# A change to a kernel

A Trainium2 kernel in raw Bass. Each change is traced through the code before it is run; then its result is given, and at the end why.

## The inputs

From the reference program:

~~~python
kernel_name = 'mk_flamingo_gated_d2_seqx_r8_975eb1'
~~~

The reference program's inputs, by name, type and shape:

~~~text
x: float32 [8, 128, 128]
ctx_1024: float32 [8, 128, 128]
g_xattn: float32 [2]
g_ffn: float32 [2]
L0_xattn_w_q: float32 [128, 128]
L0_xattn_b_q: float32 [128]
L0_xattn_w_k: float32 [128, 128]
L0_xattn_b_k: float32 [128]
L0_xattn_w_v: float32 [128, 128]
L0_xattn_b_v: float32 [128]
L0_xattn_w_o: float32 [128, 128]
L0_xattn_b_o: float32 [128]
L0_ffn_w_gate: float32 [512, 128]
L0_ffn_w_up: float32 [512, 128]
L0_ffn_w_down: float32 [128, 512]
L1_xattn_Wq: float32 [128, 128]
L1_xattn_bq: float32 [128]
L1_xattn_Wk: float32 [128, 128]
L1_xattn_bk: float32 [128]
L1_xattn_Wv: float32 [128, 128]
L1_xattn_bv: float32 [128]
L1_xattn_Wo: float32 [128, 128]
L1_xattn_bo: float32 [128]
L1_ffn_Wg: float32 [16, 128]
L1_ffn_We_gate: float32 [16, 64, 128]
L1_ffn_We_up: float32 [16, 64, 128]
L1_ffn_We_down: float32 [16, 128, 64]
L1_ffn_Ws_gate: float32 [256, 128]
L1_ffn_Ws_up: float32 [256, 128]
L1_ffn_Ws_down: float32 [128, 256]
L1_ffn_Wsg: float32 [1, 128]
~~~

## The kernel

This version passes the check below. Parts that the changes do not touch are left out, as marked.

~~~python
from contextlib import ExitStack
import numpy as np
import concourse.bass as bass
from concourse import mybir
F32 = mybir.dt.float32
BF16 = mybir.dt.bfloat16
ALU = mybir.AluOpType
ACT = mybir.ActivationFunctionType
AX = mybir.AxisListType
B, S, D = 8, 128, 128
# ... lines 11 to 18 stand in the diff
NE, HID, SHARED = 16, 64, 256
NR = NE + 1
NC = (NE * HID + SHARED) // 128
SCALE = float(DK) ** -0.5
EPS = 1e-5
# ... lines 24 to 33 stand in the diff
def build(nc, x, ctxT, aw, fw, lw, sel, ew, out):
    es = ExitStack()
    with es:
        def sb(name, shape, dt=F32):
            return es.enter_context(nc.sbuf_tensor(name, shape, dt))
        def sem(name):
            return es.enter_context(nc.semaphore(name))
        bank = [es.enter_context(nc.psum_tensor(f"bank{i}", [128, 512], F32)) for i in range(8)]
        x_all = sb("x_all", [128, B * D])
        cT = sb("cT", [128, B * S])
        a = sb("a", [128, A_COLS])
        ones_sq = sb("ones_sq", [128, 128])
        maskb = sb("maskb", [128, 128], BF16)
        identb = sb("identb", [128, 128], BF16)
        fws = sb("fws", [128, 3 * INNER])
        lws = sb("lws", [128, L_COLS])
        sels = sb("sels", [3 * NR, NC * 128], BF16)
        ews = sb("ews", [128, NC * 3 * 128 + NR])
        tg = sb("tg", [128, 4])
        stats = sb("stats", [128, B * 6])
        mv = sb("mv", [128, B * 2])
        ve = sb("ve", [128, B])
# ... lines 56 to 71 stand in the diff
        pT = sb("pT", [128, 2, W])
# ... lines 73 to 79 stand in the diff
        fmean = sb("fmean", [128, 3])
        fclip = sb("fclip", [128, 3])
        fscale = sb("fscale", [128, 3])
        fdown = sb("fdown", [128, 1])
        fq32 = sb("fq32", [128, 3 * INNER])
        fq = sb("fq", [128, 3, INNER], BF16)
# ... lines 86 to 91 left out
        f_xqT = sb("f_xqT", [128, B * S], BF16)
        f_sil = kxf[:, 2 * B * D:3 * B * D].rearrange("p (u n) -> p u n", u=2)
        f_h = kxf[:, 3 * B * D:4 * B * D].rearrange("p (u n) -> p u n", u=2)
        f_ah = sb("f_ah", [128, B, 4])
# ... lines 96 to 102 stand in the diff
        s3 = rest1[:, 2:4, :]
        p3, pT3 = sx[:, 0:2, :], sx[:, 2:4, :]
        pn3 = pr[:, 0:2, :]
        m3 = sb("m3", [128, 2, HALF * H])
        l3 = sb("l3", [128, 2, HALF * H])
        n4 = sb("n4", [128, 2, W])
        nT4 = sb("nT4", [128, 2, W])
# ... lines 110 to 120 left out
        whi = sb("whi", [128, B, 3, NR], BF16)
        wr1 = sb("wr1", [128, B, NR])
        wT = sb("wT", [3 * NR, B * S], BF16)
# ... lines 124 to 144 stand in the diff
            return bank[6 if n >= HALF else 6 + n % 2]
        XSTEPS = 4
# ... lines 147 to 154 stand in the diff
            for s in range(2):
                sp.wait_ge(sm["e_res"], s + 1)
                sp.dma_start(out[:, s * W:(s + 1) * W], x_all[:, s * W:(s + 1) * W]).then_inc(sm["stored"], 16)
            sp.wait_ge(sm["stored"], 32)
        @block.gpsimd
        def _(pool):
            nc.gpsimd.memset(identb[:, :], 0.0).then_inc(sm["ident_ok"], 1)
            nc.gpsimd.memset(maskb[:, :], 0.0).then_inc(sm["ident_ok"], 1)
            pool.wait_ge(sm["ident_ok"], 2)
            nc.gpsimd.affine_select(out=identb[:, :], in_=identb[:, :], compare_op=ALU.not_equal, fill=1.0,
                                    base=0, pattern=[[-1, 128]], channel_multiplier=1).then_inc(sm["ident_ok"], 1)
            nc.gpsimd.affine_select(out=maskb[:, :], in_=maskb[:, :], compare_op=ALU.is_ge, fill=MASKED,
                                    base=0, pattern=[[-1, 128]], channel_multiplier=1).then_inc(sm["ident_ok"], 1)
            nc.gpsimd.memset(ones_sq[:, :], 1.0).then_inc(sm["const_ok"], 1)
            nc.gpsimd.memset(mhalf[:, :], -0.5).then_inc(sm["const_ok"], 1)
            nc.gpsimd.memset(top2[:, :, :], 3e38).then_inc(sm["const_ok"], 1)
            pool.wait_ge(sm["const_ok"], 3)
            def rstd_of(r, s):
                hs = slice(s * HALF, (s + 1) * HALF)
                pool.wait_ge(sm[f"ln_mv{s}"], HALF * (r + 1))
                nc.gpsimd.tensor_scalar(ve[:, hs], mv[:, :].rearrange("p (b t) -> p b t", t=2)[:, hs, 1], EPS, None,
# ... lines 176 to 187 stand in the diff
                                    x_all[:, :].rearrange("p (b d) -> p b d", d=D),
                                    gbo[:, :].unsqueeze(1).to_broadcast([128, B, D]), ALU.add).then_inc(sm["x_bo"], 1)
            pool.wait_ge(sm["w_scale"], 1)
            for m in range(3):
                nc.gpsimd.tensor_scalar(fq32[:, bass.ts(m, INNER)], fws[:, bass.ts(m, INNER)], fscale[:, m:m + 1],
                                        MAGIC, ALU.mult, ALU.add).then_inc(sm["w_r32"], 1)
            for m in range(3):
                pool.wait_ge(sm["w_r32"], m + 1)
                nc.gpsimd.tensor_scalar(fq32[:, bass.ts(m, INNER)], fq32[:, bass.ts(m, INNER)], MAGIC, 1.0,
                                        ALU.subtract, ALU.min).then_inc(sm["w_clipd"], 1)
            for m in range(3):
# ... lines 199 to 204 stand in the diff
            for b in range(HALF, B):
                last = nc.gpsimd.tensor_scalar(tok(f_xn, b), tok(x_all, b), mv[:, 2 * b:2 * b + 1], rstd[:, b:b + 1],
                                               ALU.subtract, ALU.mult)
            last.then_inc(sm["f_xn1"], 1)
            pool.wait_ge(sm["gbo3_ok"], 1)
            def bias_into_x(s):
                pool.wait_ge(sm["n3r"], s + 1)
                xs = x_all[:, s * W:(s + 1) * W].rearrange("p (b d) -> p b d", d=D)
                nc.gpsimd.tensor_tensor(xs, xs, gbo3[:, :].unsqueeze(1).to_broadcast([128, HALF, D]),
                                        ALU.add).then_inc(sm["x_bo3"], 1)
            for s in range(2):
                rstd_of(2, s)
                bias_into_x(s)
                rstd_of(3, s)
# ... lines 219 to 265 stand in the diff
            def vo_copy(s):
                act.wait_ge(sm["vop"], s + 1)
# ... lines 268 to 281 stand in the diff
                    kq_copy(0)
                pT_copy(2)
                if not last:
                    exp(n + 1, 1)
# ... lines 286 to 305 stand in the diff
            attn(B - 1, False, True)
            def xqT_copy(s):
                act.wait_ge(sm["f_xqTp"], s + 1)
                nc.scalar.activation(f_xqT[:, s * W:(s + 1) * W], bank[5 * (1 - s)][:, :].bitcast(BF16)[:, 0:W],
                                     ACT.Copy).then_inc(sm["f_xqTs"], 1)
            def silu(n):
                u = n % 2
                act.wait_ge(sm["f_gp"], n + 1)
                nc.scalar.activation(f_sil[:, u, :], bank[1 + u][:, :], ACT.Silu,
                                     scale=f_deq[:, 0, bass.ds(n, 1)]).then_inc(sm["f_silr"], 1)
            def hidden_scale(n):
                u = n % 2
                act.wait_ge(sm["f_hstep"], STEPS2 * n + 3)
                nc.scalar.activation(f_ht[:, u, :], f_h[:, u, :], ACT.Identity,
                                     scale=f_ah[:, n, 2:3]).then_inc(sm["f_htr"], 1)
            def hT_copy(n):
                u = n % 2
                act.wait_ge(sm["f_hTp"], n + 1)
                nc.scalar.activation(f_hqT[:, u, :], bank[5][:, :].bitcast(BF16)[:, 0:INNER],
                                     ACT.Copy).then_inc(sm["f_hTs"], 1)
            def xT3_copy(s):
                act.wait_ge(sm["t3p"], s + 1)
                nc.scalar.activation(nT3[:, s, :], bank[7][:, :], ACT.Copy).then_inc(sm["t3s"], 1)
            def exp3(s):
                act.wait_ge(sm["s3r"], s + 1)
                nc.scalar.activation(p3[:, s, :], s3[:, s, :], ACT.Exp, scale=SCALE).then_inc(sm["p3r"], 1)
            def pT3_copy(s):
                act.wait_ge(sm["pt3p"], s + 1)
                nc.scalar.activation(pT3[:, s, :], bank[7][:, :], ACT.Copy).then_inc(sm["pt3s"], 1)
            def xT4_copy(s):
                act.wait_ge(sm["t4p"], s + 1)
                nc.scalar.activation(nT4[:, s, :], bank[5 + 2 * s][:, :], ACT.Copy).then_inc(sm["t4s"], 1)
            def logits_copy(s):
                act.wait_ge(sm["lgp"], s + 1)
                nc.scalar.activation(lg[:, s * HALF:(s + 1) * HALF, :],
                                     bank[5 + 2 * s][:, 0:HALF * NR].rearrange("p (b e) -> p b e", e=NR),
                                     ACT.Copy).then_inc(sm["lgs"], 1)
# ... lines 343 to 346 left out
            def wT_copy(s):
                act.wait_ge(sm["wTp"], s + 1)
                nc.scalar.activation(wT[:, s * W:(s + 1) * W], bank[5 + 2 * s][:, :].bitcast(BF16)[0:3 * NR, 0:W],
                                     ACT.Copy).then_inc(sm["wTs"], 1)
# ... lines 351 to 386 left out
            for k in range(2 * NC):
# ... lines 388 to 403 left out
                elif k == 9:
                    wT_copy(1)
        @block.vector
        def _(dve):
# ... lines 408 to 412 left out
            def wait_rstd(r, s):
                dve.wait_ge(sm[f"ln_mv{s}"], HALF * (r + 1))
                dve.wait_ge(sm[f"ln_rstd{s}"], r + 1)
# ... lines 416 to 423 stand in the diff
            def normalize_half(s):
                wait_rstd(0, s)
                for b in range(HALF):
                    last = normalize(xn[:, s, b * D:(b + 1) * D], HALF * s + b)
# ... lines 428 to 478 stand in the diff
                V.bn_stats(tok(stats, n, 6), tok(x_all, n)).then_inc(sm[f"ln_stats{s}"], 1)
            def attn(n, before, before2, half=0):
                def top(j):
                    dve.wait_ge(sm["a_S"], 4 * n + j + 1)
                    V.tensor_reduce(mx[:, j, :], bank[j][:, :].rearrange("p (h k) -> p h k", h=4), AX.X,
                                    ALU.max).then_inc(sm["a_mx"], 1)
                def sub(j):
                    dve.wait_ge(sm["a_mx"], 4 * n + j + 1)
                    if before:
                        dve.wait_ge(sm["a_exp"], 4 * n + j - 3)
                    V.tensor_tensor(sx[:, j, :].rearrange("p (h k) -> p h k", h=4),
                                    bank[j][:, :].rearrange("p (h k) -> p h k", h=4),
                                    mx[:, j, :].unsqueeze(2).to_broadcast([128, 4, S]),
                                    ALU.subtract).then_inc(sm["a_sub"], 1)
# ... lines 493 to 510 stand in the diff
                attn(n, True, True, 0)
            for n in range(HALF + 2, B):
                attn(n, True, True, 1)
            aggregate(1, 0)
            residual(B - 2)
            layer_stats(B - 2, 1)
            def x_normalize(s):
                wait_rstd(1, s)
                for b in range(s * HALF, (s + 1) * HALF):
                    last = normalize(f_xn[:, b * D:(b + 1) * D], b)
                last.then_inc(sm[f"f_xn{s}"], 1)
            def x_quantize(s):
                hs = slice(s * HALF, (s + 1) * HALF)
                at = lambda k: XSTEPS * s + k - 1
# ... lines 525 to 529 left out
                dve.wait_ge(sm["f_xstep"], at(2))
                V.tensor_scalar(f_a[:, 1, hs], f_a[:, 0, hs], QMIN, 1.0 / 127.0, ALU.max, ALU.mult)\
                    .then_inc(sm["f_xstep"], 1)
                dve.wait_ge(sm["f_xstep"], at(3))
                V.reciprocal(f_a[:, 2, hs], f_a[:, 1, hs]).then_inc(sm["f_xstep"], 1)
                V.tensor_scalar(f_deq[:, 0, hs], f_a[:, 1, hs], fclip[:, 0:1], None, ALU.mult).then_inc(sm["f_deqr"], 1)
                V.tensor_scalar(f_deq[:, 1, hs], f_a[:, 1, hs], fclip[:, 1:2], None, ALU.mult).then_inc(sm["f_deqr"], 1)
                dve.wait_ge(sm["f_xstep"], at(4))
                V.tensor_tensor(seqs(f_t), seqs(f_xn), f_a[:, 2, hs].unsqueeze(2).to_broadcast([128, HALF, D]),
                                ALU.mult).then_inc(sm["f_xstep"], 1)
                dve.wait_ge(sm["f_xstep"], at(5))
                V.tensor_scalar(cols(f_xq), cols(f_t), MAGIC, MAGIC, ALU.add, ALU.subtract).then_inc(sm["f_xqr"], 1)
# ... lines 542 to 544 left out
            def hidden_round(n):
                u = n % 2
                dve.wait_ge(sm["f_htr"], n + 1)
                V.tensor_scalar(f_hq[:, u, :], f_ht[:, u, :], MAGIC, MAGIC,
                                ALU.add, ALU.subtract).then_inc(sm["f_hqr"], 1)
            def ffn_residual(n):
                dve.wait_ge(sm["f_yp"], n + 1)
                V.scalar_tensor_tensor(tok(x_all, n), down_bank(n)[:, 0:D], f_ah[:, n, 3:4], tok(x_all, n),
                                       ALU.mult, ALU.add).then_inc(sm["f_res"], 1)
            def ffn_stats(n):
                dve.wait_ge(sm["f_res"], n + 1)
                V.bn_stats(tok(stats, n, 6), tok(x_all, n)).then_inc(sm[f"ln_stats{n // HALF}"], 1)
            def ffn(n, before, before2):
                u = n % 2
                at = lambda k: STEPS2 * n + k
                dve.wait_ge(sm["f_up"], n + 1)
                dve.wait_ge(sm["f_silr"], n + 1)
                V.scalar_tensor_tensor(f_h[:, u, :], bank[3 + u][:, :], f_deq[:, 1, bass.ds(n, 1)], f_sil[:, u, :],
                                       ALU.mult, ALU.mult).then_inc(sm["f_hr"], 1)
# ... lines 564 to 566 left out
                dve.wait_ge(sm["f_hstep"], at(1))
# ... lines 568 to 578 left out
            def layer1_normalize(r, dst, s, done):
                wait_rstd(r, s)
                for b in range(HALF):
                    last = normalize(dst[:, s, b * D:(b + 1) * D], HALF * s + b)
# ... lines 583 to 609 left out
                V.scalar_tensor_tensor(xs, bank[7][:, :], tg[:, 1:2], xs, ALU.mult, ALU.add).then_inc(sm["x3r"], 1)
# ... lines 611 to 698 left out
            for k in range(2 * NC):
# ... lines 700 to 702 left out
                V.tensor_tensor(e_t[:, u, :], e_sil[:, u, :], bank[2 + u][:, :], ALU.mult).then_inc(sm["e_tr"], 1)
# ... lines 704 to 707 left out
                V.tensor_tensor(e_h[:, u, :], e_t[:, u, :], bank[4 + u][:, :], ALU.mult).then_inc(sm["e_hr"], 1)
# ... lines 709 to 712 left out
                elif k == 4:
                    residual3(1)
                elif k == 5:
                    layer1_normalize(3, n4, 1, "n4r")
                elif k == 7:
                    router_pick(1)
                elif k == 8:
                    router_weights(1)
                if k == NC:
                    moe_residual(0)
            moe_residual(1)
# ... lines 724 to 769 stand in the diff
            def scores(n):
                for j in range(NB):
                    rows = slice(32 * j, 32 * j + 32)
                    mm(bank[j][:, :], qT[rows, n * S:(n + 1) * S], km[rows, n, :, :].rearrange("p v t -> p (v t)"),
                       start=False, stop=True).then_inc(sm["a_S"], 1)
            def keys_times_queries(s):
                pe.wait_ge(sm["a_sub"], 4 * B - 3 + s)
                mm(bank[s][:, :], lws[:, L_WQ:L_WQ + D], kb[:, s, :], start=True, stop=True).then_inc(sm["kqp"], 1)
            def values_times_outputs(s):
                pe.wait_ge(sm["a_sub"], 4 * B - 1 + s)
                for b in range(HALF):
                    last = mm(bank[2 + s][:, b * D:(b + 1) * D], vb[:, s, b * S:(b + 1) * S],
                              lws[:, L_WO:L_WO + D], start=True, stop=True)
                last.then_inc(sm["vop"], 1)
# ... lines 784 to 840 stand in the diff
            attn(B - 1, False, True)
            def xq_transposes(s):
                pe.wait_ge(sm["f_xqr"], s + 1)
                for b in range(s * HALF, (s + 1) * HALF):
                    c = b - s * HALF
                    last = nc.tensor.transpose(bank[5 * (1 - s)][:, :].bitcast(BF16)[:, c * S:(c + 1) * S],
                                               f_xq[:, b * D:(b + 1) * D], identb[:, :])
                last.then_inc(sm["f_xqTp"], 1)
            pe.wait_ge(sm["a_Ts"], 4 * B)
            xq_transposes(0)
            def gate_up(n):
# ... lines 852 to 855 left out
                for m, done in enumerate(("f_gp", "f_up")):
                    mm(bank[1 + 2 * m + u][:, :], f_xqT[:, bass.ts(n, S)], fq[:, m, :],
                       start=True, stop=True).then_inc(sm[done], 1)
            def h_transposes(n):
# ... lines 860 to 863 left out
                for c in range(4):
                    last = nc.tensor.transpose(bank[5][:, :].bitcast(BF16)[:, c * S:(c + 1) * S],
                                               f_hq[:, u, c * 128:(c + 1) * 128], identb[:, :])
                last.then_inc(sm["f_hTp"], 1)
            def down(n):
# ... lines 869 to 874 left out
                for c in range(4):
                    last = mm(down_bank(n)[:, 0:D], f_hqT[:, u, c * S:(c + 1) * S], fq[:, 2, c * D:(c + 1) * D],
                              start=(c == 0), stop=(c == 3))
                last.then_inc(sm["f_yp"], 1)
            def each(s, f):
                for b in range(HALF):
                    last = f(b, slice(b * S, (b + 1) * S))
                return last
            def x3_transposes(s):
                pe.wait_ge(sm["n3r"], s + 1)
                each(s, lambda b, c: nc.tensor.transpose(bank[7][:, c], n3[:, s, c], ident)).then_inc(sm["t3p"], 1)
            def scores3_bias(s):
                if s == 1:
                    pe.wait_ge(sm["t3s"], 2)
                mm(bank[7 * s][:, :], lws[:, L_BQ:L_BQ + 128], kb[:, s, :], start=True, stop=False)
            def scores3(s):
                pe.wait_ge(sm["t3s"], s + 1)
                each(s, lambda b, c: mm(bank[7 * s][:, c], nT3[:, s, c], kq[:, s, c],
                                        start=False, stop=(b == HALF - 1))).then_inc(sm["s3p"], 1)
            def p3_transposes(s):
                pe.wait_ge(sm["pn3r"], s + 1)
                each(s, lambda b, c: nc.tensor.transpose(bank[7][:, c], pn3[:, s, c], ident)).then_inc(sm["pt3p"], 1)
            def y3_proj(s):
                pe.wait_ge(sm["pt3s"], s + 1)
                each(s, lambda b, c: mm(bank[7][:, c], pT3[:, s, c], vo[:, s, c],
                                        start=True, stop=True)).then_inc(sm["y3p"], 1)
# ... lines 901 to 933 left out
            def down_proj(k):
                s, c, u = k // NC, k % NC, k % 2
                pe.wait_ge(sm["e_hr"], k + 1)
                for b in range(HALF):
                    last = mm(bank[6 + s][:, b * D:(b + 1) * D], e_h[:, u, b * S:(b + 1) * S], expert(c)[2],
# ... lines 939 to 977 left out
            pe.wait_ge(sm["ld_e"], 16)
# ... lines 979 to 982 left out
            pe.wait_ge(sm["ld_s"], 16)
            spread_weights(0)
            for k in range(2 * NC):
# ... lines 986 to 994 left out
                elif k == 3:
                    y3_proj(1)
                elif k == 5:
                    x4_transposes(1)
                elif k == 6:
                    logits(1)
                elif k == 8:
                    w_transposes(1)
def kernel(**inputs):
    import concourse.bacc as bacc
    import ml_dtypes
# ... lines 1006 to 1011 stand in the diff
        return w.reshape(-1, 128, D).transpose(2, 0, 1)
    def down_chunks(w):
        return w.T.reshape(-1, 128, D).transpose(1, 0, 2)
    x = i["x"].transpose(1, 0, 2).reshape(S, B * D)
# ... lines 1016 to 1025 stand in the diff
    lw = np.concatenate([
        i["L1_xattn_Wq"], i["L1_xattn_Wk"].T, i["L1_xattn_Wv"].T, i["L1_xattn_Wo"].T, sees,
        all_rows(i["L1_xattn_bo"]), np.broadcast_to(i["L1_xattn_bq"].reshape(D, 1), (D, 128)),
        i["L1_xattn_bk"].reshape(D, 1), i["L1_xattn_bv"].reshape(D, 1)], axis=1)
    owner = np.minimum(np.arange(NC * 128) // HID, NE)
    sel = np.tile((np.arange(NR)[:, None] == owner[None, :]), (3, 1)).astype(ml_dtypes.bfloat16)
    gate = chunks(np.concatenate([i["L1_ffn_We_gate"].reshape(NE * HID, D), i["L1_ffn_Ws_gate"]]))
    up = chunks(np.concatenate([i["L1_ffn_We_up"].reshape(NE * HID, D), i["L1_ffn_Ws_up"]]))
    down = down_chunks(np.concatenate([i["L1_ffn_We_down"].transpose(1, 0, 2).reshape(D, NE * HID),
                                       i["L1_ffn_Ws_down"]], axis=1))
    ew = np.concatenate([np.stack([gate, up, down], axis=2).reshape(128, NC * 3 * 128),
                         i["L1_ffn_Wg"].T, i["L1_ffn_Wsg"].T], axis=1)
# ... lines 1038 to 1046 left out
~~~

## The check

Each version is built for the chip and then run in the instruction-level simulator with its race detector on. The run must end, and the outputs must be finite and agree with the reference within bounds. A version can fail by a data race, a semaphore race, a deadlock, NaN or inf, wrong values, a read of memory that it has not written, or a refusal by the build. The simulator fills memory that was never written with NaN and refuses most reads of bytes that still belong to an earlier tile.

## Change 1, to the kernel above

~~~diff
--- before.py
+++ after.py
@@ -11,8 +11,6 @@
 H, DK = 16, 8
 NB = 4
 HG = H // NB
-VH = 8 * 128
-DIAG = 128 + DK
 INNER = 512
 KEYS = 8
 HALF = 4
@@ -24,10 +22,11 @@
 QMIN = 1e-5
 MAGIC = 1.5 * 2.0 ** 23
 MASKED = -1e30
-A_WQ, A_WK, A_WV, A_WO, A_ID, A_BO, A_BV = (128 * k for k in range(7))
-A_BQ, A_BK, A_GX, A_GF = 896, 897, 898, 900
-A_MK = 902
-A_COLS = 906
+A_WQ, A_WK, A_ID = 0, 128, 256
+A_BQ, A_BK, A_GX, A_GF, A_MK = 384, 385, 386, 388, 390
+A_1 = 394
+A_WV, A_WO, A_BO, A_BV = (A_1 + 128 * k for k in range(4))
+A_COLS = A_1 + 512
 L_WQ, L_WK, L_WV, L_WO, L_SEES, L_BO, L_BQ = (128 * k for k in range(7))
 L_BK, L_BV = 896, 897
 L_COLS = 898
@@ -56,16 +55,18 @@
         mhalf = sb("mhalf", [128, B])
         rstd = sb("rstd", [128, B])
         ident = a[:, A_ID:A_ID + 128]
-        values = sb("values", [128, B * D])
-        vm = sb("vm", [128, VH + VH + 128])
+        vz = sb("vz", [128, B, NB, HG, 32])
+        ob = sb("ob", [128, NB, 32])
         W = HALF * 128
         xn = sb("xn", [128, 2, W])
         xnT = sb("xnT", [128, 2, W])
         full = sb("full", [128, 4, W])
         rest1 = sb("rest1", [128, 4, W])
         qT = sb("qT", [128, B * S])
+        kT = sb("kT", [128, B * S])
         km = sb("km", [128, B, HG, S])
-        kT = sb("kT", [128, B * S])
+        vraw = rest1[:, 0:2, :].rearrange("p u n -> p (u n)")
+        raw3 = full
         mx = sb("mx", [128, NB, 4])
         sx = sb("sx", [128, NB, W])
         pr = sb("pr", [128, NB, W])
@@ -73,7 +74,6 @@
         gbo = sb("gbo", [128, D])
         gbo3 = sb("gbo3", [128, D])
         table = sb("table", [128, 2])
-        lsum = sb("lsum", [128, S])
         rl = sb("rl", [128, S])
         oT = sb("oT", [128, S])
         fabs = sb("fabs", [128, 3])
@@ -96,7 +96,8 @@
         f_ht = kxf[:, 4 * B * D:5 * B * D].rearrange("p (u n) -> p u n", u=2)
         f_hq = sb("f_hq", [128, 2, INNER], BF16)
         f_hqT = sb("f_hqT", [128, 2, INNER], BF16)
-        kb, vb = xn, xnT
+        kb = sb("kb", [128, 2, W])
+        vb = sb("vb", [128, 2, W])
         kq = sb("kq", [128, 2, W])
         vo = sb("vo", [128, 2, W])
         n3, nT3 = full[:, 0:2, :], full[:, 2:4, :]
@@ -124,21 +125,29 @@
         e_sil = full[:, 0:2, :]
         e_t = xnT
         e_h = rest1[:, 0:2, :]
-        names = """ld_x ld_c0 ld_c1 ld_a ld_f ld_l ld_s ld_e stored ident_ok const_ok gates_ok v_proj v_ok
+        names = """ld_x0 ld_x1 ld_c0 ld_c1 ld_a1 ld_a2 ld_f ld_l ld_s ld_e stored ident_ok const_ok gates_ok v_proj v_raw v_ok vz_zero ob_zero ob_ok
             ln_stats0 ln_stats1 ln_mv0 ln_mv1 ln_ve0 ln_ve1 ln_rstd0 ln_rstd1
-            a_xn a_xT a_xTs k_proj q_proj q_ok k_ok km_ok
-            gbo_ok gbo3_ok x_bo x_bo3 vm_zero vm_ok a_vm a_S a_mx a_sub a_exp a_T a_Ts a_PV a_ls a_rl a_on a_y a_res
+            a_xn a_xT a_xTs k_proj k_ok q_proj q_ok km_ok raw_ok
+            gbo_ok gbo3_ok x_bo x_bo3 a_S a_mx a_sub a_exp a_T a_Ts a_PV a_rl a_on a_y a_res
             w_abs w_sum w_mean w_clip w_scale w_deq w_r32 w_clipd w_q
             f_xn0 f_xn1 f_xstep f_deqr f_xqr f_xqTp f_xqTs f_gp f_up f_silr f_hr f_hstep f_htr f_hqr
             f_hTp f_hTs f_yp f_res
-            k3p k3s v3p v3s kqp kqs vop vos n3r t3p t3s s3p m3r s3r p3r l3r r3r pn3r pt3p pt3s y3p x3r
+            k3s v3s kqp kqs vop vos n3r t3p t3s s3p m3r s3r p3r l3r r3r pn3r pt3p pt3s y3p x3r
             n4r t4p t4s lgp lgs r_top r_two r_rest r_chosen r_le r_ex r_exc r_den r_rden r_wt r_split wTp wTs
             e_Gp e_gp e_up e_silr e_tr e_hr e_yp e_res""".split()
         sm = {n: sem(n) for n in names}
         block = es.enter_context(nc.Block())
-        def diagonal(u, half):
-            at = u * VH + 64 * half
-            return vm[:, at:at + 8 * DIAG].rearrange("p (h e) -> p h e", e=DIAG)[:, :, 0:DK]
+        def values_of(b):
+            flat = vz[:, b, :, :, :].rearrange("p j v e -> p (j v e)")
+            return bass.AP(flat.tensor, flat.offset,
+                           [list(flat.ap[0]), [HG * 32 + DK, NB], [32, HG], [1, DK]])
+        def job(n, j):
+            return 4 * n + j + min(max(n - 1, 0), 4)
+        def tile_copies(i):
+            for n in range(1, 5):
+                if i == job(n, NB):
+                    return "raw_ok", n
+            return "a_Ts", i + 1 - sum(i > job(n, NB) for n in range(1, 5))
         def tok(t, n, w=128):
             return t[:, bass.ts(n, w)]
         def down_bank(n):
@@ -147,8 +156,9 @@
         STEPS2 = 4
         @block.sync
         def _(sp):
-            sp.dma_start(x_all[:, :], x).then_inc(sm["ld_x"], 16)
-            sp.dma_start(a[:, :], aw).then_inc(sm["ld_a"], 16)
+            sp.dma_start(x_all[:, 0:W], x[:, 0:W]).then_inc(sm["ld_x0"], 16)
+            sp.dma_start(a[:, 0:A_1], aw[:, 0:A_1]).then_inc(sm["ld_a1"], 16)
+            sp.dma_start(x_all[:, W:2 * W], x[:, W:2 * W]).then_inc(sm["ld_x1"], 16)
             sp.dma_start(fws[:, :], fw).then_inc(sm["ld_f"], 16)
             sp.wait_ge(sm["ld_f"], 16)
             sp.dma_start(ews[:, :], ew).then_inc(sm["ld_e"], 16)
@@ -176,12 +186,24 @@
                                         ALU.add).then_inc(sm[f"ln_ve{s}"], 1)
                 pool.wait_ge(sm[f"ln_ve{s}"], r + 1)
                 nc.gpsimd.tensor_tensor(rstd[:, hs], ve[:, hs], mhalf[:, hs], ALU.pow).then_inc(sm[f"ln_rstd{s}"], 1)
-            nc.gpsimd.memset(vm[:, :], 0.0).then_inc(sm["vm_zero"], 1)
+            nc.gpsimd.memset(vz[:, :, :, :, :], 0.0).then_inc(sm["vz_zero"], 1)
+            nc.gpsimd.memset(ob[:, :, :], 0.0).then_inc(sm["ob_zero"], 1)
             rstd_of(0, 0)
             rstd_of(0, 1)
-            pool.wait_ge(sm["vm_zero"], 1)
-            for u in range(2):
-                nc.gpsimd.memset(diagonal(u, 1 - u), 1.0).then_inc(sm["vm_ok"], 1)
+            pool.wait_ge(sm["ob_zero"], 1)
+            for j in range(NB):
+                nc.gpsimd.memset(ob[:, j, DK * j:DK * (j + 1)], 1.0).then_inc(sm["ob_ok"], 1)
+            def spread_values(s):
+                pool.wait_ge(sm["ld_a2"], 16)
+                pool.wait_ge(sm["vz_zero"], 1)
+                pool.wait_ge(sm["v_raw"], s + 1)
+                for b in range(HALF * s, HALF * (s + 1)):
+                    nc.gpsimd.tensor_tensor(values_of(b),
+                                            vraw[:, b * D:(b + 1) * D].rearrange("p (j v d) -> p j v d", j=NB, v=HG),
+                                            a[:, A_BV:A_BV + D].rearrange("p (j v d) -> p j v d", j=NB, v=HG),
+                                            ALU.add).then_inc(sm["v_ok"], 1)
+            spread_values(0)
+            spread_values(1)
             pool.wait_ge(sm["gbo_ok"], 1)
             pool.wait_ge(sm["a_xn"], 2)
             nc.gpsimd.tensor_tensor(x_all[:, :].rearrange("p (b d) -> p b d", d=D),
@@ -199,6 +221,14 @@
                 pool.wait_ge(sm["w_clipd"], m + 1)
                 nc.gpsimd.tensor_scalar(fq[:, m, :], fq32[:, bass.ts(m, INNER)], -1.0, None,
                                         ALU.max).then_inc(sm["w_q"], 1)
+            pool.wait_ge(sm["ld_l"], 16)
+            for i in range(4):
+                product, done, s = ((kb, "k3s"), (vb, "v3s"))[i % 2] + (i // 2,)
+                pool.wait_ge(sm["raw_ok"], i + 1)
+                nc.gpsimd.tensor_tensor(product[:, s, :].rearrange("p (b t) -> p b t", b=HALF),
+                                        raw3[:, i, :].rearrange("p (b t) -> p b t", b=HALF),
+                                        lws[:, L_SEES:L_SEES + S].unsqueeze(1).to_broadcast([128, HALF, S]),
+                                        ALU.mult).then_inc(sm[done], 1)
             rstd_of(1, 0)
             rstd_of(1, 1)
             pool.wait_ge(sm["ln_rstd1"], 2)
@@ -219,47 +249,46 @@
         @block.scalar
         def _(act):
             act.dma_start(cT[:, 0:W], ctxT[:, 0:W]).then_inc(sm["ld_c0"], 16)
+            act.dma_start(a[:, A_1:A_COLS], aw[:, A_1:A_COLS]).then_inc(sm["ld_a2"], 16)
             act.dma_start(cT[:, W:2 * W], ctxT[:, W:2 * W]).then_inc(sm["ld_c1"], 16)
             act.dma_start(lws[:, :], lw).then_inc(sm["ld_l"], 16)
             act.dma_start(sels[:, :], sel).then_inc(sm["ld_s"], 16)
-            act.wait_ge(sm["ld_a"], 16)
+            act.wait_ge(sm["ld_a1"], 16)
             nc.scalar.activation(tg[:, :], a[:, A_GX:A_GX + 4], ACT.Tanh).then_inc(sm["gates_ok"], 1)
-            act.wait_ge(sm["gates_ok"], 1)
-            nc.scalar.activation(gbo[:, :], a[:, A_BO:A_BO + D], ACT.Copy, scale=tg[:, 0:1]).then_inc(sm["gbo_ok"], 1)
             def k_copy(s):
                 act.wait_ge(sm["k_proj"], s + 1)
-                nc.scalar.activation(kT[:, s * W:(s + 1) * W], bank[2 * s][:, :], ACT.Identity,
+                nc.scalar.activation(kT[:, s * W:(s + 1) * W], bank[4 + 3 * s][:, :], ACT.Identity,
                                      bias=a[:, A_BK:A_BK + 1]).then_inc(sm["k_ok"], 1)
             def q_copy(s):
                 act.wait_ge(sm["q_proj"], s + 1)
-                nc.scalar.activation(qT[:, s * W:(s + 1) * W], bank[2 * s + 1][:, :], ACT.Identity,
+                nc.scalar.activation(qT[:, s * W:(s + 1) * W], bank[5][:, :], ACT.Identity,
                                      bias=a[:, A_BQ:A_BQ + 1]).then_inc(sm["q_ok"], 1)
+            def v_copy(s):
+                act.wait_ge(sm["v_proj"], s + 1)
+                nc.scalar.activation(vraw[:, s * W:(s + 1) * W], bank[4 + 3 * s][:, :],
+                                     ACT.Copy).then_inc(sm["v_raw"], 1)
             def xT_copy(s):
                 act.wait_ge(sm["a_xT"], s + 1)
-                nc.scalar.activation(xnT[:, s, :], bank[6 + s][:, :], ACT.Copy).then_inc(sm["a_xTs"], 1)
+                nc.scalar.activation(xnT[:, s, :], bank[6][:, :], ACT.Copy).then_inc(sm["a_xTs"], 1)
             k_copy(0)
             xT_copy(0)
             q_copy(0)
             k_copy(1)
             xT_copy(1)
+            v_copy(0)
             q_copy(1)
+            v_copy(1)
+            act.wait_ge(sm["gates_ok"], 1)
+            act.wait_ge(sm["ld_a2"], 16)
+            nc.scalar.activation(gbo[:, :], a[:, A_BO:A_BO + D], ACT.Copy, scale=tg[:, 0:1]).then_inc(sm["gbo_ok"], 1)
             act.wait_ge(sm["ld_l"], 16)
             nc.scalar.activation(gbo3[:, :], lws[:, L_BO:L_BO + D], ACT.Copy,
                                  scale=tg[:, 1:2]).then_inc(sm["gbo3_ok"], 1)
-            def sums_copy(n, u):
-                act.wait_ge(sm["a_PV"], 4 * n + 2 * u + 2)
-                nc.scalar.activation(lsum[64 * u:64 * u + 64, :], bank[6 + u][64 - 64 * u:128 - 64 * u, 0:S],
-                                     ACT.Copy).then_inc(sm["a_ls"], 1)
             def exp(n, j, first=False):
                 act.wait_ge(sm["a_sub"], 4 * n + j + 1)
                 if not first:
-                    act.wait_ge(sm["a_T"], 4 * n + j - 3)
+                    act.wait_ge(sm["a_T"], job(n - 1, j) + 1)
                 nc.scalar.activation(pr[:, j, :], sx[:, j, :], ACT.Exp, scale=SCALE).then_inc(sm["a_exp"], 1)
-            def masked_values(n, u, first=False):
-                if not first:
-                    act.wait_ge(sm["a_PV"], 4 * n - 2 + 2 * u)
-                nc.scalar.activation(diagonal(u, u), values[:, bass.ds(n * D + 64 * u, 64)]
-                                     .rearrange("p (h e) -> p h e", e=DK), ACT.Copy).then_inc(sm["a_vm"], 1)
             def kq_copy(s):
                 act.wait_ge(sm["kqp"], s + 1)
                 nc.scalar.activation(kq[:, s, :], bank[s][:, :], ACT.Copy).then_inc(sm["kqs"], 1)
@@ -268,14 +297,21 @@
                 nc.scalar.activation(vo[:, s, :], bank[2 + s][:, :], ACT.Copy).then_inc(sm["vos"], 1)
             def attn(n, first, last):
                 def pT_copy(j):
-                    act.wait_ge(sm["a_T"], 4 * n + j + 1)
+                    act.wait_ge(sm["a_T"], job(n, j) + 1)
                     if not first or j >= 2:
                         act.wait_ge(sm["a_PV"], 4 * n + j - 1)
-                    nc.scalar.activation(pT[:, j % 2, :], bank[4 + j % 2][:, :], ACT.Copy).then_inc(sm["a_Ts"], 1)
+                    nc.scalar.activation(pT[:, j % 2, :], bank[4 + job(n, j) % 2][:, :],
+                                         ACT.Copy).then_inc(sm["a_Ts"], 1)
+                def layer1_copy():
+                    i = n - 1
+                    act.wait_ge(sm["a_T"], job(n, NB) + 1)
+                    act.wait_ge(sm["ld_l"], 16)
+                    nc.scalar.activation(raw3[:, i, :], bank[4 + job(n, NB) % 2][:, :], ACT.Identity,
+                                         bias=lws[:, (L_BK, L_BV)[i % 2]:(L_BK, L_BV)[i % 2] + 1])\
+                        .then_inc(sm["raw_ok"], 1)
                 pT_copy(0)
                 exp(n, 3, first)
                 pT_copy(1)
-                masked_values(n, 1, first)
                 if not last:
                     exp(n + 1, 0)
                 if last:
@@ -286,20 +322,16 @@
                 else:
                     kq_copy(1)
                 pT_copy(3)
-                sums_copy(n, 0)
+                if 1 <= n <= 4:
+                    layer1_copy()
                 if not last:
-                    masked_values(n + 1, 0)
                     exp(n + 1, 2)
                 else:
                     nc.scalar.activation(table[:, 0:1], tg[:, 0:1], ACT.Silu)
                     vo_copy(0)
                     vo_copy(1)
-                sums_copy(n, 1)
             for j in range(3):
                 exp(0, j, True)
-            act.wait_ge(sm["v_ok"], 2)
-            act.wait_ge(sm["vm_ok"], 2)
-            masked_values(0, 0, True)
             attn(0, True, False)
             for n in range(1, B - 1):
                 attn(n, False, False)
@@ -416,8 +448,8 @@
             def normalize(dst, n):
                 return V.tensor_scalar(dst, tok(x_all, n), mv[:, bass.ds(2 * n, 1)], rstd[:, bass.ds(n, 1)],
                                        ALU.subtract, ALU.mult)
-            dve.wait_ge(sm["ld_x"], 16)
             for s in range(2):
+                dve.wait_ge(sm[f"ld_x{s}"], 16)
                 for b in range(s * HALF, (s + 1) * HALF):
                     V.bn_stats(stats[:, 6 * b:6 * b + 6], x_all[:, b * D:(b + 1) * D]).then_inc(sm[f"ln_stats{s}"], 1)
                 aggregate(0, s)
@@ -428,51 +460,34 @@
                 last.then_inc(sm["a_xn"], 1)
             def k_masked(s):
                 dve.wait_ge(sm["k_ok"], s + 1)
+                dve.wait_ge(sm["ld_a1"], 16)
                 for v in range(HG):
                     V.tensor_scalar(km[:, HALF * s:HALF * (s + 1), v, :],
                                     kT[:, s * W:(s + 1) * W].rearrange("p (b t) -> p b t", b=HALF),
                                     a[:, A_MK + v:A_MK + v + 1], None, ALU.mult).then_inc(sm["km_ok"], 1)
-            def layer1_masked(s):
-                for p, done, b, product, bias in (("k3p", "k3s", 6, kb, L_BK), ("v3p", "v3s", 4, vb, L_BV)):
-                    dve.wait_ge(sm[p], s + 1)
-                    V.scalar_tensor_tensor(product[:, s, :].rearrange("p (b t) -> p b t", b=HALF),
-                                           bank[b + s][:, :].rearrange("p (b t) -> p b t", b=HALF),
-                                           lws[:, bias:bias + 1],
-                                           lws[:, L_SEES:L_SEES + S].unsqueeze(1).to_broadcast([128, HALF, S]),
-                                           ALU.add, ALU.mult).then_inc(sm[done], 1)
             normalize_half(0)
             k_masked(0)
             normalize_half(1)
-            k_masked(1)
             dve.wait_ge(sm["ld_f"], 16)
             V.tensor_reduce(fabs[:, :], fws[:, :].rearrange("p (m n) -> p m n", m=3), AX.X, ALU.add,
                             apply_absolute_value=True).then_inc(sm["w_abs"], 1)
-            for s in range(2):
-                dve.wait_ge(sm["v_proj"], s + 1)
-                V.tensor_tensor(values[:, s * W:(s + 1) * W].rearrange("p (b d) -> p b d", d=D),
-                                bank[4 + s][:, :].rearrange("p (b d) -> p b d", d=D),
-                                a[:, A_BV:A_BV + D].unsqueeze(1).to_broadcast([128, HALF, D]),
-                                ALU.add).then_inc(sm["v_ok"], 1)
-            dve.wait_ge(sm["ld_l"], 16)
-            layer1_masked(0)
-            dve.wait_ge(sm["w_sum"], 1)
-            V.tensor_scalar(fmean[:, :], bank[0][:, 0:3], 1.0 / (INNER * D), None, ALU.mult).then_inc(sm["w_mean"], 1)
-            dve.wait_ge(sm["w_mean"], 1)
-            V.tensor_scalar(fclip[:, :], fmean[:, :], QMIN, None, ALU.max).then_inc(sm["w_clip"], 1)
-            dve.wait_ge(sm["w_clip"], 1)
-            V.reciprocal(fscale[:, :], fclip[:, :]).then_inc(sm["w_scale"], 1)
-            V.tensor_tensor(fdown[:, :], fclip[:, 2:3], tg[:, 2:3], ALU.mult).then_inc(sm["w_deq"], 1)
-            layer1_masked(1)
+            k_masked(1)
+            def weight_scales():
+                dve.wait_ge(sm["w_sum"], 1)
+                V.tensor_scalar(fmean[:, :], bank[7][:, 0:3], 1.0 / (INNER * D), None, ALU.mult).then_inc(sm["w_mean"], 1)
+                dve.wait_ge(sm["w_mean"], 1)
+                V.tensor_scalar(fclip[:, :], fmean[:, :], QMIN, None, ALU.max).then_inc(sm["w_clip"], 1)
+                dve.wait_ge(sm["w_clip"], 1)
+                V.reciprocal(fscale[:, :], fclip[:, :]).then_inc(sm["w_scale"], 1)
+                V.tensor_tensor(fdown[:, :], fclip[:, 2:3], tg[:, 2:3], ALU.mult).then_inc(sm["w_deq"], 1)
             def heads_out(n):
-                dve.wait_ge(sm["a_ls"], 2 * n + 2)
-                V.reciprocal(rl[:, :], lsum[:, :]).then_inc(sm["a_rl"], 1)
+                dve.wait_ge(sm["a_PV"], 4 * n + 4)
+                V.reciprocal(rl[:, :], bank[6 + n % 2][:, S:2 * S]).then_inc(sm["a_rl"], 1)
                 dve.wait_ge(sm["a_rl"], n + 1)
-                for u in range(2):
-                    V.tensor_tensor(oT[64 * u:64 * u + 64, :], bank[6 + u][64 * u:64 * u + 64, 0:S],
-                                    rl[64 * u:64 * u + 64, :], ALU.mult).then_inc(sm["a_on"], 1)
+                V.tensor_tensor(oT[:, :], bank[6 + n % 2][:, 0:S], rl[:, :], ALU.mult).then_inc(sm["a_on"], 1)
             def residual(n):
                 dve.wait_ge(sm["a_y"], n + 1)
-                V.scalar_tensor_tensor(tok(x_all, n), bank[7][:, S:2 * S], tg[:, 0:1], tok(x_all, n),
+                V.scalar_tensor_tensor(tok(x_all, n), bank[6 + n % 2][:, 2 * S:3 * S], tg[:, 0:1], tok(x_all, n),
                                        ALU.mult, ALU.add).then_inc(sm["a_res"], 1)
             def layer_stats(n, s):
                 dve.wait_ge(sm["a_res"], n + 1)
@@ -493,18 +508,20 @@
                 top(0)
                 sub(0)
                 top(1)
+                if before2:
+                    residual(n - 2)
                 sub(1)
                 top(2)
+                if before2:
+                    layer_stats(n - 2, half)
                 sub(2)
                 top(3)
                 sub(3)
-                if before2:
-                    residual(n - 2)
                 if before:
                     heads_out(n - 1)
-                if before2:
-                    layer_stats(n - 2, half)
-            dve.wait_ge(sm["x_bo"], 1)
+                if n == 0:
+                    weight_scales()
+                    dve.wait_ge(sm["x_bo"], 1)
             attn(0, False, False)
             attn(1, True, False)
             for n in range(2, HALF + 2):
@@ -724,46 +741,55 @@
         @block.tensor
         def _(pe):
             mm = nc.tensor.matmul
-            pe.wait_ge(sm["ld_a"], 16)
-            pe.wait_ge(sm["const_ok"], 3)
+            def free_tile_bank(i):
+                if i == 0:
+                    pe.wait_ge(sm["v_raw"], 1)
+                elif i == 1:
+                    pe.wait_ge(sm["q_ok"], 2)
+                else:
+                    pe.wait_ge(sm[tile_copies(i - 2)[0]], tile_copies(i - 2)[1])
+            pe.wait_ge(sm["ld_a1"], 16)
+            def x_transposes(s):
+                pe.wait_ge(sm["a_xn"], s + 1)
+                if s == 1:
+                    pe.wait_ge(sm["a_xTs"], 1)
+                for b in range(HALF):
+                    last = nc.tensor.transpose(bank[6][:, b * S:(b + 1) * S], xn[:, s, b * D:(b + 1) * D], ident)
+                last.then_inc(sm["a_xT"], 1)
             def q_proj(s):
-                pe.wait_ge(sm["a_xn"], s + 1)
-                for b in range(HALF):
-                    last = nc.tensor.transpose(bank[6 + s][:, b * S:(b + 1) * S], xn[:, s, b * D:(b + 1) * D], ident)
-                last.then_inc(sm["a_xT"], 1)
                 pe.wait_ge(sm["a_xTs"], s + 1)
-                mm(bank[2 * s + 1][:, :], a[:, A_WQ:A_WQ + D], xnT[:, s, :], start=True, stop=True)\
+                if s == 1:
+                    pe.wait_ge(sm["q_ok"], 1)
+                mm(bank[5][:, :], a[:, A_WQ:A_WQ + D], xnT[:, s, :], start=True, stop=True)\
                     .then_inc(sm["q_proj"], 1)
             def k_proj(s):
                 pe.wait_ge(sm[f"ld_c{s}"], 16)
-                mm(bank[2 * s][:, :], a[:, A_WK:A_WK + D], cT[:, s * W:(s + 1) * W], start=True, stop=True)\
+                mm(bank[4 + 3 * s][:, :], a[:, A_WK:A_WK + D], cT[:, s * W:(s + 1) * W], start=True, stop=True)\
                     .then_inc(sm["k_proj"], 1)
-            k_proj(0)
-            q_proj(0)
-            k_proj(1)
-            q_proj(1)
-            for s in range(2):
+            def v_proj(s):
+                pe.wait_ge(sm["ld_a2"], 16)
+                pe.wait_ge(sm["k_ok"], s + 1)
                 for b in range(HALF):
-                    last = mm(bank[4 + s][:, b * D:(b + 1) * D], cT[:, (HALF * s + b) * S:(HALF * s + b + 1) * S],
+                    last = mm(bank[4 + 3 * s][:, b * D:(b + 1) * D],
+                              cT[:, (HALF * s + b) * S:(HALF * s + b + 1) * S],
                               a[:, A_WV:A_WV + D], start=True, stop=True)
                 last.then_inc(sm["v_proj"], 1)
-            pe.wait_ge(sm["ld_l"], 16)
-            for s in range(2):
-                if s == 1:
-                    pe.wait_ge(sm["w_abs"], 1)
-                    pe.wait_ge(sm["k_ok"], 1)
-                    mm(bank[0][:, 0:3], ones_sq[:, :], fabs[:, :], start=True, stop=True).then_inc(sm["w_sum"], 1)
-                pe.wait_ge(sm["a_xTs"], s + 1)
-                mm(bank[6 + s][:, :], lws[:, L_WK:L_WK + D], cT[:, s * W:(s + 1) * W],
-                   start=True, stop=True).then_inc(sm["k3p"], 1)
-                pe.wait_ge(sm["v_ok"], s + 1)
-                mm(bank[4 + s][:, :], lws[:, L_WV:L_WV + D], cT[:, s * W:(s + 1) * W],
-                   start=True, stop=True).then_inc(sm["v3p"], 1)
+            def weight_sums():
+                pe.wait_ge(sm["const_ok"], 3)
+                pe.wait_ge(sm["w_abs"], 1)
+                pe.wait_ge(sm["v_raw"], 2)
+                mm(bank[7][:, 0:3], ones_sq[:, :], fabs[:, :], start=True, stop=True).then_inc(sm["w_sum"], 1)
+            def layer1_proj(i):
+                n, weights = i + 1, (L_WK, L_WV)[i % 2]
+                pe.wait_ge(sm["ld_l"], 16)
+                free_tile_bank(job(n, NB))
+                mm(bank[4 + job(n, NB) % 2][:, :], lws[:, weights:weights + D], cT[:, (i // 2) * W:(i // 2 + 1) * W],
+                   start=True, stop=True).then_inc(sm["a_T"], 1)
             def y_proj(n):
-                pe.wait_ge(sm["a_on"], 2 * n + 2)
-                mm(bank[7][:, S:2 * S], oT[:, :], a[:, A_WO:A_WO + D], start=True, stop=True).then_inc(sm["a_y"], 1)
-            def score_mask(n, j, first):
-                if not first:
+                pe.wait_ge(sm["a_on"], n + 1)
+                mm(bank[6 + n % 2][:, 2 * S:3 * S], oT[:, :], a[:, A_WO:A_WO + D], start=True, stop=True).then_inc(sm["a_y"], 1)
+            def score_mask(n, j):
+                if n:
                     pe.wait_ge(sm["a_sub"], 4 * n + j - 3)
                 mm(bank[j][:, :], identb[:, :], maskb[:, :].unsqueeze(1).to_broadcast([128, 4, S]),
                    start=True, stop=False)
@@ -784,57 +810,70 @@
             def attn(n, first, last_one):
                 def next_mask(j):
                     if not last_one:
-                        score_mask(n + 1, j, False)
-                        if j == NB - 1:
-                            scores(n + 1)
+                        score_mask(n + 1, j)
                     else:
                         (keys_times_queries, values_times_outputs)[j // 2](j % 2)
                 def transposes(j):
+                    i = job(n, j)
                     pe.wait_ge(sm["a_exp"], 4 * n + j + 1)
-                    if not first or j >= 2:
-                        pe.wait_ge(sm["a_Ts"], 4 * n + j - 1)
+                    free_tile_bank(i)
                     for g in range(4):
-                        last = nc.tensor.transpose(bank[4 + j % 2][:, g * S:(g + 1) * S],
+                        last = nc.tensor.transpose(bank[4 + i % 2][:, g * S:(g + 1) * S],
                                                    pr[:, j, g * S:(g + 1) * S], ident)
                     last.then_inc(sm["a_T"], 1)
                 def pv(j):
-                    u = j // 2
                     pe.wait_ge(sm["a_Ts"], 4 * n + j + 1)
-                    if j % 2 == 0:
-                        pe.wait_ge(sm["a_vm"], 2 * n + u + 1)
-                        if not first:
-                            if u == 0:
-                                pe.wait_ge(sm["a_on"], 2 * n - 1)
-                            else:
-                                pe.wait_ge(sm["a_res"], n)
-                    for g in range(4):
-                        h = 4 * j + g
-                        last = mm(bank[6 + u][:, 0:S], vm[:, h * 128:(h + 1) * 128], pT[:, j % 2, g * S:(g + 1) * S],
-                                  start=(h % 8 == 0), stop=(h % 8 == 7))
+                    if j == 0 and n >= 2:
+                        pe.wait_ge(sm["a_res"], n - 1)
+                    for g in range(HG):
+                        probs = pT[:, j % 2, g * S:(g + 1) * S]
+                        out_rows = slice(32 * g, 32 * g + 32)
+                        mm(bank[6 + n % 2][out_rows, 0:S], vz[:, n, j, g, :], probs,
+                           start=(j == 0), stop=(j == NB - 1), skip_group_check=True)
+                    for g in range(HG):
+                        probs = pT[:, j % 2, g * S:(g + 1) * S]
+                        out_rows = slice(32 * g, 32 * g + 32)
+                        last = mm(bank[6 + n % 2][out_rows, S:2 * S], ob[:, j, :], probs,
+                                  start=False, stop=(j == NB - 1), skip_group_check=True)
                     last.then_inc(sm["a_PV"], 1)
                 transposes(0)
                 next_mask(0)
                 transposes(1)
                 next_mask(1)
                 pv(0)
-                if not first:
-                    y_proj(n - 1)
                 transposes(2)
                 next_mask(2)
                 pv(1)
                 next_mask(3)
+                if not last_one:
+                    if n + 1 == HALF:
+                        pe.wait_ge(sm["q_ok"], 2)
+                        pe.wait_ge(sm["km_ok"], 2 * HG)
+                    scores(n + 1)
                 transposes(3)
                 pv(2)
+                if 1 <= n <= 4:
+                    layer1_proj(n - 1)
+                if not first:
+                    y_proj(n - 1)
                 pv(3)
+            k_proj(0)
+            x_transposes(0)
+            k_proj(1)
+            q_proj(0)
             pe.wait_ge(sm["ident_ok"], 4)
-            pe.wait_ge(sm["w_mean"], 1)
-            pe.wait_ge(sm["km_ok"], 2 * HG)
-            pe.wait_ge(sm["q_ok"], 2)
             for j in range(NB):
-                score_mask(0, j, True)
+                score_mask(0, j)
+            pe.wait_ge(sm["q_ok"], 1)
+            pe.wait_ge(sm["km_ok"], HG)
             scores(0)
-            pe.wait_ge(sm["k3s"], 2)
-            pe.wait_ge(sm["v3s"], 2)
+            x_transposes(1)
+            v_proj(0)
+            q_proj(1)
+            v_proj(1)
+            weight_sums()
+            pe.wait_ge(sm["v_ok"], B)
+            pe.wait_ge(sm["ob_ok"], NB)
             attn(0, True, False)
             for n in range(1, B - 1):
                 attn(n, False, False)
@@ -1006,6 +1045,8 @@
     from concourse.bass_utils import run_bass_kernel_spmd
     i = {k: np.asarray(v) for k, v in inputs.items()}
     f32 = np.float32
+    def out_rows(w):
+        return w.reshape(NB, HG, DK, D).transpose(1, 0, 2, 3).reshape(D, D)
     def all_rows(v):
         return np.broadcast_to(v.reshape(1, -1), (128, v.size))
     def chunks(w):
@@ -1016,10 +1057,11 @@
     ctxT = i["ctx_1024"].transpose(2, 0, 1).reshape(D, B * S)
     of_group = (np.arange(D)[:, None] // DK % HG == np.arange(HG)[None, :]).astype(f32)
     aw = np.concatenate([
-        i["L0_xattn_w_q"].T, i["L0_xattn_w_k"].T, i["L0_xattn_w_v"].T, i["L0_xattn_w_o"].T,
-        np.eye(128, dtype=f32), all_rows(i["L0_xattn_b_o"]), all_rows(i["L0_xattn_b_v"]),
+        i["L0_xattn_w_q"].T, i["L0_xattn_w_k"].T, np.eye(128, dtype=f32),
         i["L0_xattn_b_q"].reshape(D, 1), i["L0_xattn_b_k"].reshape(D, 1),
-        all_rows(i["g_xattn"]), all_rows(i["g_ffn"]), of_group], axis=1)
+        all_rows(i["g_xattn"]), all_rows(i["g_ffn"]), of_group,
+        i["L0_xattn_w_v"].T, out_rows(i["L0_xattn_w_o"].T),
+        all_rows(i["L0_xattn_b_o"]), all_rows(i["L0_xattn_b_v"])], axis=1)
     fw = np.concatenate([i["L0_ffn_w_gate"].T, i["L0_ffn_w_up"].T,
                          down_chunks(i["L0_ffn_w_down"]).reshape(128, INNER)], axis=1)
     sees = (np.arange(D)[:, None] // DK == np.arange(S)[None, :] % H).astype(f32)
~~~

### Trace

1. Hunks in order.
- Constants: VH and DIAG go; the `a` columns split at A_1 = 394, A_COLS stays 906.
- Buffers: `values`, `vm`, `lsum` go; `vz` [128,8,4,4,32], `ob` [128,4,32] arrive; `kT` moves before `km`; `vraw` aliases rest1[0:2], `raw3` aliases full.
- `kb`, `vb` stop aliasing xn, xnT and get their own tensors.
- Semaphores: ld_x0/1, ld_a1/2, v_raw, vz_zero, ob_zero, ob_ok, raw_ok arrive; k3p, v3p, a_vm, a_ls go. Helpers `values_of`, `job`, `tile_copies`.
- sync: x and `a` loads split. gpsimd: memsets, `spread_values`, and the four products into kb/vb with k3s/v3s.
- scalar: projections copied from banks 4, 5, 6, 7; `layer1_copy` into raw3; sums_copy and masked_values go.
- vector: `layer1_masked` goes; `weight_scales` on bank 7 moves into attn(0); heads_out and residual use bank 6+n%2.
- tensor: projections in banks 4 to 7; `free_tile_bank`; `layer1_proj`; pv by column tile; the waits on k3s and v3s before attn go.
- host: aw reordered, w_o rows permuted by `out_rows`.

2. Does the job numbering match a_T? job(0,j) = 0..3; job(1,j) = 4..7 and job(1,4) = 8; job(2,j) = 9..12, 13; job(4,j) = 19..22, 23; job(5,0) = 24; job(7,3) = 35. PE issues transposes 0,1,2,3, then layer1_proj for n = 1..4, the same order. tile_copies(9) subtracts one and gives a_Ts 9, which is n=2, j=0. tile_copies(8) gives raw_ok 1. The numbering agrees, and bank 4 + i%2 is freed by the copy of job i-2.

3. First tile uses: job 0 takes bank 4, last read by v_copy(0), covered by `sm["v_raw"], 1`. Job 1 takes bank 5, covered by q_ok 2. Bank 6: x_transposes(1) waits a_xTs 1, and q_proj(1) waits a_xTs 2 before pv(0). Bank 7: v_proj(1) waits k_ok 2, weight_sums waits v_raw 2.

4. Can pv of n=1 write bank 7 before DVE has read the weight sums? It waits a_Ts 5, behind a_T 5, a_exp 5 and a_sub 5. sub(0) of attn(1) follows `dve.wait_ge(sm["w_mean"], 1)` in weight_scales. The read is finished by then.

5. pv accumulation: at j=0 the vz matmul for quadrant g has start=True, which clears that quadrant's bits for the whole bank (the Trainium skill, PSUM page). The ob matmul with start=False then lands on clear bits in columns S:2S and overwrites; for j = 1..3 both accumulate. y_proj(n-1) has start=True in the other parity's bank, after a_on n, when both halves have been consumed. For n=2, bank 6 waits a_res 1, which follows the read of 2S:3S by residual(0). In n=7, a_res 6 covers residual(5). Numerically sound: output row 32g + 8j + d holds head 4j+g, and `out_rows` transposes (j, g) to (g, j) to match. ob puts ones in columns 8j..8j+7 for each j, so rows 32g+8j+d hold that head's sum, with none of them zero.

6. values_of: flat stride between j is HG*32 + DK = 136, so head (j, v) starts at 128j + 32v + 8j, within the 512 elements of a sequence. vz is zeroed first (vz_zero), and PE waits v_ok 8 and ob_ok 4. The pool operands are SBUF.

7. Loads: k_copy reads a[A_BK] after ld_a1 on the scalar queue. spread_values and v_proj wait ld_a2. y_proj reads A_WO behind v_proj's ld_a2 wait. fdown reads tg before the x_bo wait; w_sum sits behind v_raw 2, a later ScalarE instruction than Tanh, and the skill calls that queue strict FIFO. No gap is taken from it.

8. Deadlock? GpSimd waits raw_ok 1..4 after w_scale; those come from ScalarE in attn 1..4, which need ld_l and PE. x_bo precedes these waits, and attn(1) on DVE needs only x_bo. heads_out(n-1) ends DVE's attn(n) and feeds y_proj(n-1) before pv(3) of n; residual(n-2) in attn(n) needs y_proj(n-2) from PE's attn(n-1). No cycle.

9. Removed waits: who now orders kb and vb? GpSimd writes them with `.then_inc(sm[done], 1)` on k3s/v3s. The old PE text had `pe.wait_ge(sm["k3s"], 2)` and `pe.wait_ge(sm["v3s"], 2)` before attn(0); both are gone. Reader: `keys_times_queries(s)` waits only `sm["a_sub"], 4 * B - 3 + s`, that is 29 and 30, then reads kb[:, s, :]. `values_times_outputs(s)` waits a_sub 31 and 32, then reads vb[:, s, ...]. Both bodies are printed whole.

10. Is there an indirect order? a_sub 29 comes from DVE in attn(7). DVE's waits in attn are a_S, a_mx, a_exp, a_y, a_PV, a_rl, a_res and, once, x_bo; x_bo comes before the products in GpSimd's stream. ScalarE's waits in attn are a_T, a_PV, a_sub, ld_l, kqp and vop. PE's are a_exp, a_Ts, a_res, a_on, raw_ok, ld_l, a_sub, q_ok, km_ok. raw_ok orders the ScalarE write of raw3, an input to the product, not the product itself. GpSimd's later increments (ln_ve1, ln_rstd) are taken by wait_rstd(1, s) in x_normalize, after attn(7). So no path leads from the GpSimd writes of kb/vb to the PE reads.

11. In time, the last raw_ok comes in attn(4), and GpSimd has about two sequences' work to finish its products, so values are likely correct on a usual schedule; yet nothing orders the accesses. A GpSimd stream delayed by fq work would let PE read unwritten kb, but that is only possible.

12. Remaining: space grows by about 11.5 KiB; left-out lines hide the total and the definition of kxf. raw3 shares full with n3, whose writers wait later ln_rstd increments from GpSimd, issued after the products.

13. Weighing: banks, counts, and arithmetic close. The open fault is the SBUF read of kb (then vb) by TensorE with no order after the GpSimd write, present on every schedule for the race detector. The forecast is a data race, first at keys_times_queries(0).

Verdict before the run: it fails with a data race (chance of passing: 6 in 100).

### Result

The version failed with a data race.

~~~text
RaceCondition: Single-core race (core 0)
READ(kb) without proper synchronization with prior op WRITE(kb) which is Pool instruction #41, but this READ is only synchronized with Pool instructions through #31.
Prior Instruction I-128 :  PL TensorTensor wait:S[raw_ok]>=1 out=[dt.float32@kb_set:[[1024, 128], [1, 512]]] in=[dt.float32@full_set:[[2048, 128], [1, 512]], dt.float32@lws_set+512:[[898, 128], [0, 4], [1, 128]]] op=AluOpType.mult  update:S[k3s]++1
Current Instruction I-1883 :  PE Matmult wait:S[a_sub]>=29 out=[dt.float32@bank0_set:[[512, 128], [1, 512]]] in=[dt.float32@kb_set:[[1024, 128], [1, 512]], dt.float32@lws_set:[[898, 128], [1, 128]]] start_tensor_calc=True stop_tensor_calc=True tile_size=(128, 128) tile_position=(0, 0)  update:S[kqp]++1
~~~

## Trying a fix

Step 9 found this fault: I-1883 is `keys_times_queries(0)`, waiting only a_sub 29, and I-128 is the first product into kb, Pool #41, beyond the #31 that PE has seen. PE needs k3s before kb and, by the same slip, v3s before vb.

~~~diff
--- before.py
+++ after.py
@@ -801,7 +801,9 @@
             def keys_times_queries(s):
                 pe.wait_ge(sm["a_sub"], 4 * B - 3 + s)
+                pe.wait_ge(sm["k3s"], s + 1)
                 mm(bank[s][:, :], lws[:, L_WQ:L_WQ + D], kb[:, s, :], start=True, stop=True).then_inc(sm["kqp"], 1)
             def values_times_outputs(s):
                 pe.wait_ge(sm["a_sub"], 4 * B - 1 + s)
+                pe.wait_ge(sm["v3s"], s + 1)
                 for b in range(HALF):
                     last = mm(bank[2 + s][:, b * D:(b + 1) * D], vb[:, s, b * S:(b + 1) * S],
~~~

k3s and v3s each rise once per half, in the order s = 0, 1, so count s + 1 covers exactly the half read. The products need only raw_ok 1 to 4, all given by attn(4), so the waits in attn(7) close no cycle. `scores3_bias` reads kb later on PE, behind the same waits. The remaining risk is a hidden second race, likely around kxf or full, whose other users stand partly in left-out lines. Chance of passing: 86 in 100.

The patched version passed the check.

The passing run shows that no fault remains that the check reports; it tested both added waits together, and the patched version was not run on a chip. The patch cures the fault and leaves the products on GpSimd. The forecast's "The products need only raw_ok 1 to 4" is false: `pool.wait_ge(sm["ld_l"], 16)` and the `w_scale` wait also come first, without closing a cycle. Its kxf risk rested on left-out lines.

## Why change 1 failed

The rule is in the skill's overview: engines run independently, and only semaphores order them. Before the change, `pe.wait_ge(sm["k3s"], 2)` and `pe.wait_ge(sm["v3s"], 2)` protected both reads.

A chip has no order there either, so a late GpSimd could leave stale bytes to be read. The slack may usually hide this (not run).

The trace in hindsight. The forecast was right. Steps 9 and 10 decided it. The result confirms this for `kb`; `vb` has the same missing order, but no message names it.

Step 8 is false in "attn(1) on DVE needs only x_bo": it also waits for `a_S`, `a_mx`, `a_exp`, `a_PV` and `a_rl`. Step 10 is false in "(ln_ve1, ln_rstd) are taken by wait_rstd(1, s)": that helper waits for `ln_mv` and `ln_rstd`; `ln_ve1` is waited for on Pool. Its list of VectorE waits also omits `w_sum`, `w_mean` and `w_clip`, and its TensorE list omits `v_raw`. None of these opens a path.

Step 12 leaned on left-out lines; step 11's timing is an estimate.

To carry over. When a change moves a buffer's producer to another engine or deletes a consumer's wait, follow the remaining waits before the read back, through other engines too: at least one path must lead to the completion of the producing instruction. A wait on the producer's input, here `raw_ok`, does not order its output.
